# A change to a kernel

A Trainium2 kernel in raw Bass. Each change is traced through the code before it is run; then its result is given, and at the end why.

## The inputs

From the reference program:

~~~python
kernel_name = 'mk_decoder_preln_d2_seqx_r4_c74ec9'
~~~

The reference program's inputs, by name, type and shape:

~~~text
x: float32 [32, 112, 256]
ctx_768: float32 [32, 375, 192]
L0_attn_W_qk: float32 [256, 1024]
L0_attn_b_qk: float32 [1024]
L0_attn_W_v: float32 [256, 512]
L0_attn_b_v: float32 [512]
L0_attn_W_out: float32 [512, 256]
L0_attn_b_out: float32 [256]
L0_attn_ln_gamma: float32 [256]
L0_attn_ln_beta: float32 [256]
L0_xattn_Wq: float32 [256, 256]
L0_xattn_bq: float32 [256]
L0_xattn_Wk: float32 [256, 192]
L0_xattn_bk: float32 [256]
L0_xattn_Wv: float32 [256, 192]
L0_xattn_bv: float32 [256]
L0_xattn_Wo: float32 [256, 256]
L0_xattn_bo: float32 [256]
L0_ffn_gate_w: float32 [256, 8]
L0_ffn_gate_b: float32 [8]
L0_ffn_w1: float32 [8, 256, 1024]
L0_ffn_b1: float32 [8, 1024]
L0_ffn_w2: float32 [8, 1024, 256]
L0_ffn_b2: float32 [8, 256]
L1_attn_ln_g: float32 [256]
L1_attn_ln_b: float32 [256]
L1_attn_W_in: float32 [256, 1152]
L1_attn_b_in: float32 [1152]
L1_attn_W_out: float32 [512, 256]
L1_attn_b_out: float32 [256]
L1_attn_gamma_q: float32 [128]
L1_attn_beta_q: float32 [128]
L1_attn_gamma_k: float32 [128]
L1_attn_beta_k: float32 [128]
L1_xattn_norm_g: float32 [256]
L1_xattn_norm_b: float32 [256]
L1_xattn_tnorm_g: float32 [192]
L1_xattn_tnorm_b: float32 [192]
L1_xattn_Wq: float32 [256, 256]
L1_xattn_bq: float32 [256]
L1_xattn_Wk: float32 [192, 256]
L1_xattn_bk: float32 [256]
L1_xattn_Wv: float32 [192, 256]
L1_xattn_bv: float32 [256]
L1_ffn_router_w: float32 [8, 256]
L1_ffn_w1: float32 [8, 256, 512]
L1_ffn_w2: float32 [8, 512, 256]
~~~

## The kernel

This version passes the check below. Parts that the changes do not touch are left out, as marked.

~~~python
from contextlib import ExitStack
import numpy as np
import concourse.bass as bass
from concourse import mybir
ALU = mybir.AluOpType
ACT = mybir.ActivationFunctionType
F32 = mybir.dt.float32
AX_X = mybir.AxisListType.X
P = 128
EPS = 1e-5
GROUP = 4
ONE = 1
# ... lines 13 to 20 left out
class Chain:
    def __init__(self, eng, sem, before=0, length=None):
        self.eng, self.sem, self.before, self.length, self.n = eng, sem, before, length, 0
    def __call__(self, ins):
        self.n += 1
        ins.then_inc(self.sem, 1)
        self.eng.wait_ge(self.sem, self.before + self.n)
    def close(self):
        assert self.length == self.n, (self.length, self.n)
def decoder(nc, d, out):
    B, T, D = d["x"].shape
    NG = B // GROUP
    GT = GROUP * T
    KD = D // P
    NKV = d["ctx_768"].shape[1]
    DC = d["ctx_768"].shape[2]
    KB = 125
    NJ = NKV // KB
    C1 = DC - P
    XH, XD = 16, D // 16
# ... lines 41 to 44 left out
    E = 8
    SLOTS = 2 * P
    HALVES = (2 * B * T - E) // P + E
    PAIRED = HALVES // 2
    NT = PAIRED + E // 2
    ctx = ExitStack()
    with ctx:
        def sb(name, shape, dt=F32):
            return ctx.enter_context(nc.sbuf_tensor(name, shape, dt))
# ... lines 54 to 70 left out
        psum = ctx.enter_context(nc.psum_tensor("banks", [P, 8, 512], F32))
        bank = [psum[:, i, :] for i in range(8)]
        x = sb("x_res", [T, B, D])
        mv = sb("x_mean_var", [T, B, 2])
        rstd = sb("x_rstd", [T, B])
# ... lines 76 to 109 left out
        def first_stage(name, shape):
            return early.enter_context(nc.sbuf_tensor(name, shape, F32))
# ... lines 112 to 118 left out
        w.bo = first_stage("w_bo", [T, D])
# ... lines 120 to 184 left out
        with nc.Block() as block:
# ... lines 186 to 196 left out
            def _(pool):
# ... lines 198 to 201 left out
                for n in range(2):
                    wt = xa[n]
# ... lines 204 to 206 left out
            def _(dve):
# ... lines 208 to 212 left out
                dve.tensor_tensor(w.bo[:], w.bo[:], bank[0][0:T, 0:D], ALU.add)
# ... lines 214 to 256 left out
        def fold_dve(dve, fold_chain):
# ... lines 258 to 263 left out
            for k in range(KD):
# ... lines 265 to 267 left out
                for wt in (xa[1].wk, xa[1].wv):
                    fold(dve.tensor_scalar(wt[0:n, k, :], wt[0:n, k, :], xa[1].gb[0:n, 4 + k:5 + k], None,
                                           ALU.mult))
            fold.close()
        def bias_rows(pe, n, to, rows_ps):
            for at, bias in ((0, xa[n].bq), (D, xa[n].bk)):
                for m in range(KD):
                    last = pe.matmul(to[0:1, at + m * P:at + (m + 1) * P], bias[:, m:m + 1], ident[:],
                                     start=True, stop=True)
            last.then_inc(rows_ps, 1)
        def rows_by_head(act, by_head, ps, rows_ready):
            for n in range(2):
                turned = ps[0:1, n * D:(n + 1) * D].rearrange("o (p h d) -> o h d p", h=2, d=XD)
                for h in range(2):
                    act.activation(by_head[:, n, h, :].rearrange("o (d p) -> o d p", d=XD), turned[:, h],
                                   ACT.Copy).then_inc(rows_ready, 1)
        def bias_cols(pe, by_head, to, cols_ps):
            for n in range(2):
                for h in range(2):
                    last = pe.matmul(to[:, 2 * n + h:2 * n + h + 1], by_head[:, n, h, :], ident[0:1, 0:1],
                                     start=True, stop=True)
            last.then_inc(cols_ps, 1)
        def bias_by_head(act, n, ps):
            act.activation(xa[n].bq[:], ps[:, 0:2], ACT.Copy, scale=XD ** -0.5)
            act.activation(xa[n].bk[:], ps[:, 2:4], ACT.Copy)
        def weights_by_head(act, n):
            for k in range(2):
                for h in range(2):
                    keys = xa[n].wk[:, k, :].rearrange("c (p h d) -> c h d p", h=2, d=XD)
                    act.activation(xa[n].wkh[:, k, h, :].rearrange("c (d p) -> c d p", d=XD), keys[:, h], ACT.Copy)
                    queries = xa[n].wq[:, k, :].rearrange("c (p h d) -> c h d p", h=2, d=XD)
                    act.activation(xa[n].wqh[:, k, h, :].rearrange("c (d p) -> c d p", d=XD), queries[:, h],
                                   ACT.Copy, scale=XD ** -0.5)
        def mean_var(dve, chain, six, stats, tmp, width):
            chain(dve.tensor_tensor(tmp[:, 0, :], six[:, :, 1], six[:, :, 4], ALU.add))
            chain(dve.tensor_tensor(tmp[:, 1, :], six[:, :, 1], six[:, :, 4], ALU.subtract))
# ... lines 304 to 325 left out
        env.nc, env.d, env.B, env.T, env.D, env.NG, env.GT, env.KD = (
            nc, d, B, T, D, NG, GT, KD)
        env.NKV, env.DC, env.KB, env.NJ, env.C1, env.XH, env.XD, env.AH = (
            NKV, DC, KB, NJ, C1, XH, XD, AH)
        env.AD, env.E, env.bank, env.x, env.mv, env.rstd, env.ident, env.norm_tmp = (
            AD, E, bank, x, mv, rstd, ident, norm_tmp)
        env.stat6, env.scratch, env.w, env.xa, env.sem, env.count, env.start_counts = (
            stat6, scratch, w, xa, sem, count, start_counts)
        env.psum, env.XU, env.SU, env.HALF = psum, XU, SU, HALF
# ... lines 335 to 351 left out
                  gated_attention, lambda e: cross_attention(e, 1), lambda e: experts(e, 1)]
        for stage in stages[:LAST_STAGE]:
            stage(env)
            end_stage()
            if stage is self_attention:
                early.close()
def self_attention(e):
    nc, sem, bank, x, mv, rstd, ident, w = e.nc, e.sem, e.bank, e.x, e.mv, e.rstd, e.ident, e.w
# ... lines 360 to 372 stand in the diff
        def sb(name, shape):
            return st.enter_context(nc.sbuf_tensor(name, shape, F32))
        y_all = sb("sa_y", [T, B, D])
        y_mv = sb("sa_y_mv", [T, B, 2])
        y_rstd = sb("sa_y_rstd", [T, B])
# ... lines 378 to 384 stand in the diff
        mx = sb("sa_max", [T, 2, HU])
        prob = sb("sa_prob", [T, 2, HU, T])
        probT = sb("sa_probT", [T, 2, HU, T])
        total = sb("sa_total", [T, 2, 2, HU])
        oT = sb("sa_oT", [P, 2, 4, T])
        crows = sb("sa_ctx_rows", [e.KB, CROWS, e.NJ, e.DC])
        count, flag = e.count, sem
        std_asked, std_ready = flag("sa_std_asked"), flag("sa_std_ready")
        pre = flag("sa_pre")
        xn_ready = count("sa_xn_ready")
        xT_ps = count("sa_xT_ps")
        xT_ready = count("sa_xT_ready")
        q_ps, k_ps = count("sa_q_ps"), count("sa_k_ps")
        q_ready, k_ready = count("sa_q_ready"), count("sa_k_ready")
        v_ps = count("sa_v_ps")
        v_act, v_dve = count("sa_v_ready_act"), count("sa_v_ready_dve")
        s_ps = count("sa_scores_ps")
        mx_done = count("sa_max_done")
        shifted = count("sa_shifted")
        exp_done = count("sa_exp_done")
        pT_ps, pT_ready = count("sa_probT_ps"), count("sa_probT_ready")
        pv_ps = count("sa_pv_ps")
        summed, weighed = count("sa_summed"), count("sa_weighed")
        oT_ready = count("sa_oT_ready")
        y_ps, y_done = count("sa_y_ps"), count("sa_y_done")
# ... lines 410 to 421 stand in the diff
            def _(sp):
                for b in range(B):
                    sp.wait_ge(c_read, ONE + least(b - CROWS + 1))
                    rows_of = e.d["ctx_768"][b].rearrange("(j p) c -> p j c", p=e.KB)
                    for at in (slice(0, R16), slice(R16, e.KB)):
# ... lines 427 to 433 stand in the diff
                        pe.wait_ge(v_act if n == 0 else v_dve, ONE + g * 2)
                        for s in range(GROUP):
                            last = pe.transpose(to[:, s * T:(s + 1) * T], xn[:, s, n * P:(n + 1) * P],
                                                ident[0:T, 0:T])
                        last.then_inc(xT_ps, 1)
                    if j in ("q", "k"):
                        wt, done, ready, to = (w.q, q_ps, q_ready, JOB[0]) if j == "q" else \
                                              (w.k, k_ps, k_ready, JOB[1])
                        if n == 0:
# ... lines 443 to 450 stand in the diff
                        if n == 0:
                            pe.wait_ge(q_ready, ONE + g * 4 + 4)
                        elif n == 1:
# ... lines 454 to 464 stand in the diff
                        pe.wait_ge(k_ready, ONE + g * 4 + 4)
# ... lines 466 to 474 stand in the diff
                    last.then_inc(s_ps, 1)
                def turn_prob(g, u):
                    pe.wait_ge(weighed, ONE + g * UNITS + u + 1)
                    pe.wait_ge(pT_ready, ONE + g * UNITS + u)
# ... lines 479 to 534 stand in the diff
                        act.activation(qT[:, r, n, :], JOB[0][:, 0:GT], ACT.Identity,
                                       bias=w.bq[:, n:n + 1]).then_inc(q_ready, 1)
                    if j == "v" and n % 2 == 0:
                        act.wait_ge(v_ps, ONE + g * GROUP + n + 1)
                        act.wait_ge(pv_ps, ONE + least(g * UNITS - UNITS))
                        act.activation(v[:, r, n, :, 0:HD], JOB[0][0:T, :].rearrange("t (h e) -> t h e", e=HD),
                                       ACT.Copy).then_inc(v_act, 1)
                def exp(g, u):
                    act.wait_ge(shifted, ONE + g * UNITS + u + 1)
                    act.activation(prob[:, u % 2], prob[:, u % 2], ACT.Exp, scale=HD ** -0.5).then_inc(exp_done, 1)
                def copy_probT(g, u):
                    act.wait_ge(pT_ps, ONE + g * UNITS + u + 1)
                    act.wait_ge(pv_ps, ONE + least(g * UNITS + u - 1))
                    act.activation(probT[:, u % 2].rearrange("t a b -> t (a b)"), TURNED[0:T, 0:HU * T],
                                   ACT.Copy).then_inc(pT_ready, 1)
                def copy_oT(g, u):
                    s, part = divmod(u, 2)
# ... lines 552 to 588 stand in the diff
                        dve.tensor_scalar(kT[:, r, n, :], JOB[1][:, 0:GT], w.bk[:, n:n + 1], None,
                                          ALU.add).then_inc(k_ready, 1)
                    if j == "v" and n % 2 == 1:
                        dve.wait_ge(v_ps, ONE + g * GROUP + n + 1)
                        dve.wait_ge(pv_ps, ONE + least(g * UNITS - UNITS))
                        dve.tensor_copy(v[:, r, n, :, 0:HD], JOB[1][0:T, :].rearrange("t (h e) -> t h e", e=HD))\
# ... lines 595 to 602 stand in the diff
                    dve.wait_ge(pT_ps, ONE + least(g * UNITS + u - 1))
                    dve.tensor_tensor(prob[:, u % 2].rearrange("t (o i) k -> t o i k", o=2), sc,
                                      wide(m4.unsqueeze(3), 3, T), ALU.subtract).then_inc(shifted, 1)
                def weigh(g, u):
                    dve.wait_ge(exp_done, ONE + g * UNITS + u + 1)
                    dve.tensor_reduce(total[:, u % 2, 0, :], prob[:, u % 2], AX_X, ALU.add).then_inc(summed, 1)
                    dve.wait_ge(summed, ONE + (g * UNITS + u) * 2 + 1)
                    dve.reciprocal(total[:, u % 2, 1, :], total[:, u % 2, 0, :]).then_inc(summed, 1)
                    dve.wait_ge(summed, ONE + (g * UNITS + u) * 2 + 2)
                    dve.tensor_tensor(prob[:, u % 2], prob[:, u % 2], wide(total[:, u % 2, 1, :].unsqueeze(2), 2, T),
                                      ALU.mult).then_inc(weighed, 1)
# ... lines 614 to 620 stand in the diff
                def context_stats(g, s):
                    dve.wait_ge(c_loaded[s % CROWS], (g * (GROUP // CROWS) + s // CROWS) * 32 + 32)
                    dve.memset(e.scratch[:, s:s + 1], 0.0)
# ... lines 624 to 657 stand in the diff
        factors_ready, moved = flag("sa_factors_ready"), count("sa_moved")
        coef = sb("sa_coef", [T, 3, B])
        HALF = 2.0 ** -0.5
        wide_ready, rows_ps, rows_ready, cols_ps = (
            flag("sa_wide_ready"), flag("sa_rows_ps"), flag("sa_rows_ready"), flag("sa_cols_ps"))
        rows = sb("sa_bias_rows", [1, 2, 2, P])
        e.start_counts()
        with nc.Block() as block:
# ... lines 666 to 675 left out
            def _(act):
                e.make_rstd_act(act, y_std, y_asked, y_tmp)
                act.wait_ge(factors_ready, 1)
                with act.Fori(0, NG) as g:
                    for s in range(GROUP):
                        b = g * GROUP + s
                        one = bass.ds(b, 1)
                        act.activation(y_all[:, b, :], y_all[:, b, :], ACT.Identity, bias=coef[:, 2, one],
# ... lines 684 to 693 left out
            def _(dve):
# ... lines 695 to 698 left out
                chain(dve.scalar_tensor_tensor(out=coef[:, 1, :], in0=mv[:, :, 0], scalar=-HALF, in1=rstd[:],
                                               op0=ALU.mult, op1=ALU.mult))
                chain(dve.tensor_scalar(coef[:, 0, :], rstd[:], HALF, 1.0, ALU.mult, ALU.add))
# ... lines 702 to 704 left out
                with dve.Fori(0, NG) as g:
                    n = 3
                    link = Chain(dve, loop_chain, g * n, n)
                    yg = y_all[:, bass.ds(g * GROUP, GROUP), :]
                    xg = x[:, bass.ds(g * GROUP, GROUP), :]
# ... lines 710 to 716 left out
def context_writer(e, layer, first, n, tag, sb):
    nc, sem, bank, ident, d = e.nc, e.sem, e.bank, e.ident, e.d
    H, HD, KB, NJ, NKV, DC, C1, VH = e.XH, e.XD, e.KB, e.NJ, e.NKV, e.DC, e.C1, e.VH
    D = e.D
# ... lines 721 to 724 left out
    TURNED = 4 if layer == 0 else 2
# ... lines 726 to 728 left out
    ctxT = sb(tag + "ctxT", [P, TURNED, 2, NKV])
# ... lines 730 to 742 left out
    def least(m):
        return max(m, 0)
    def load(sp, i):
        r, b = i % LOADS, first + i
        if layer == 0:
            sp.wait_ge(v2_ps, ONE + least(i - LOADS + 1))
# ... lines 749 to 751 left out
        else:
            sp.wait_ge(cT_ps, ONE + least(2 * (i - LOADS + 1)))
# ... lines 754 to 781 left out
    def turn(pe, i):
        pe.wait_ge(cn_ready, ONE + i + 1)
        for k in range(2):
            pe.wait_ge(cT_ready, ONE + least(2 * i + k - 1))
# ... lines 786 to 789 left out
    def project(pe, i):
# ... lines 791 to 794 left out
        for m in range(2):
            pe.wait_ge(k_low, ONE + least(2 * i + m - 1))
            for k in range(2):
                last = pe.matmul(KEYS[m][:, 0:NKV], a.wkh[:, k, m, :], ctxT[:, i % TURNED, k, :],
                                 start=(k == 0), stop=(k == 1))
            last.then_inc(k_ps, 1)
        for js, to, done, ready in ((range(2), V01[i % 2], v01_ps, v01_ready),
                                    (range(2, NJ), V2[i % 2], v2_ps, v2_ready)):
            pe.wait_ge(ready, ONE + least(i - 1))
            for j in js:
                at = j % 2 * D
                for k in range(2):
                    last = pe.matmul(to[0:KB, at:at + D], ctxT[:, i % TURNED, k, j * KB:(j + 1) * KB],
# ... lines 808 to 820 left out
    def copy_cT(act, i):
        for k in range(2):
            act.wait_ge(cT_ps, ONE + 2 * i + k + 1)
            act.wait_ge(v2_ps, ONE + least(i - 1))
            act.activation(ctxT[:, i % TURNED, k, :], TURN[k][:, 0:NKV], ACT.Copy).then_inc(cT_ready, 1)
    def scalar(act, i):
# ... lines 827 to 842 left out
        act.activation(v[0:KB, i % 2, 0:2, :, 0:HD], V01[i % 2][0:KB, :].rearrange("p (c h e) -> p c h e", c=2, e=HD),
                       ACT.Copy).then_inc(v01_ready, 1)
    def presets(dve):
        dve.memset(v[:], 0.0).then_inc(preset, 1)
        dve.wait_ge(preset, 1)
        dve.memset(v[:, :, :, :, HD:VH], 1.0).then_inc(preset, 1)
# ... lines 849 to 855 left out
    def norm(dve, i):
        r = i % LOADS
        dve.wait_ge(ctx_loaded[r], 32 * (i // LOADS) + 32)
        for j in range(NJ):
            row = (first + i) * NJ + j
            last = dve.tensor_scalar(cnat[:, r, j, 0:DC], cnat[:, r, j, 0:DC], e.cmv[:, row, 0:1],
                                     e.crstd[:, row:row + 1], ALU.subtract, ALU.mult)
        last.then_inc(cn_ready, 1)
    def vector(dve, i):
# ... lines 865 to 870 left out
        for m in range(2):
            dve.wait_ge(k_high, ONE + 2 * i + m + 1)
            dve.scalar_tensor_tensor(halves[:, i % 2, m, 1, 0:NKV], KEYS[m][:, 0:NKV], a.bk[:, m:m + 1],
                                     halves[:, i % 2, m, 0, 0:NKV], ALU.add, ALU.subtract).then_inc(k_low, 1)
# ... lines 875 to 882 left out
def project_context(e):
    nc, sem, bank = e.nc, e.sem, e.bank
    B = e.B
    with ExitStack() as st:
        def sb(name, shape, dt=F32):
            return st.enter_context(nc.sbuf_tensor(name, shape, dt))
# ... lines 889 to 933 left out
def cross_attention(e, layer):
    nc, sem, psum, bank, x, mv, rstd, ident, d = e.nc, e.sem, e.psum, e.bank, e.x, e.mv, e.rstd, e.ident, e.d
    T, D, B, NG, KD, H, HD = e.T, e.D, e.B, e.NG, e.KD, e.XH, e.XD
    KB, NJ, NKV = e.KB, e.NJ, e.NKV
    HU, SU, HALF = e.XU, e.SU, e.HALF
    a = e.xa[layer]
    n_ = f"x{layer}_"
    ST = (bank[4], bank[5])
    PV, JOB = bank[6], bank[7]
    NU = GROUP * SU
    SS = SU * NJ
    VW, VH = P // HU, e.VH
# ... lines 946 to 953 left out
    with ExitStack() as st:
        def sb(name, shape, dt=F32):
            return st.enter_context(nc.sbuf_tensor(n_ + name, shape, dt))
# ... lines 957 to 960 left out
        xn = sb("xn", [T, D])
        xnT = sb("xnT", [P, KD, T])
# ... lines 963 to 974 left out
        if layer == 0:
            oT = sb("oT", [P, KD, T])
# ... lines 977 to 981 left out
        xn_ready, xT_ps, xT_ready = count("xn_ready"), count("xT_ps"), count("xT_ready")
        q_ps, q_ready, q_cut = count("q_ps"), count("q_ready"), count("q_cut")
# ... lines 984 to 987 left out
        oT_ps, oT_ready, y_ps = count("oT_ps"), count("oT_ready"), count("y_ps")
        def since(g, per_group, n):
            return max(g * per_group + n, 0) if type(g) is int else g * per_group + n
        def all_groups(eng, group):
            group(0, True, False)
            with eng.Fori(1, NG - 1) as g:
                group(g, False, False)
            group(NG - 1, False, True)
        e.start_counts()
        with nc.Block() as block:
            @block.sync
            def _(sp):
# ... lines 1000 to 1011 left out
                def load_values(g, s):
# ... lines 1013 to 1015 left out
                    sp.dma_start(v[:, r, 0:VROW],
                                 e.v_rows[bass.ds(b, 1)].rearrange("b p n -> p (b n)")).then_inc(v_loaded[r], 16)
# ... lines 1018 to 1032 left out
                def group(g, is_first, last):
                    for s in range(GROUP):
                        if s < GROUP - 2 or not last:
                            to = (g + (s + 2) // GROUP, (s + 2) % GROUP)
                            store_query(*to)
                            load_keys(*to, 0)
                            load_query(*to)
                            load_keys(*to, 1)
                            load_values(*to)
# ... lines 1042 to 1052 left out
            def _(pe):
                def job(g, s, j):
                    b = g * GROUP + s
                    if j == "xT":
                        pe.wait_ge(xn_ready, ONE + b + 1)
                        pe.wait_ge(q_ready, ONE + b)
# ... lines 1059 to 1065 left out
                    if j == "q":
                        pe.wait_ge(xT_ready, ONE + b + 1)
# ... lines 1068 to 1087 left out
                def exponent(g, i):
# ... lines 1089 to 1094 left out
                    to = ST[i % 2][0:KB, 0:HU * T]
# ... lines 1096 to 1103 left out
                def values(g, u):
                    s, q = divmod(u, SU)
                    if q == 0:
                        pe.wait_ge(v_loaded[s % 2], g * (8 * GROUP) + 16 * (s // 2 + 1))
                    pe.wait_ge(o4_ready, ONE + g * NU + u)
                    pe.wait_ge(exp_done, ONE + g * (NU * NJ) + (u + 1) * NJ)
                    for c in range(NJ):
                        for j in range(HU):
                            at = (c * H + q * HU + j) * VH
                            last = pe.matmul(PV[j * VW:(j + 1) * VW, 0:T], v[0:KB, s % 2, at:at + VW],
                                             probT[:, u % 2, c, j, :], start=(c == 0), stop=(c == NJ - 1))
                    last.then_inc(pv_ps, 1)
                def turn_back(g, s, made_next):
                    pe.wait_ge(o4_ready, ONE + g * NU + SU * (s + 1))
                    if made_next:
                        pe.wait_ge(q_ready, ONE + since(g, GROUP, s + 4))
# ... lines 1120 to 1132 left out
                def project(g, s):
                    pe.wait_ge(oT_ready, ONE + g * GROUP + s + 1)
                    for k in range(KD):
                        last = pe.matmul(JOB[0:T, 0:D], oT[:, k, :], a.wo[:, k, :], start=(k == 0), stop=(k == KD - 1))
                    last.then_inc(y_ps, 1)
                def group(g, is_first, last):
# ... lines 1139 to 1172 left out
            def _(act):
                e.make_rstd_act(act, std_ready, std_asked, e.norm_tmp)
                def copy_xT(g, s):
# ... lines 1176 to 1178 left out
                    act.activation(xnT[:].rearrange("p k t -> p (k t)"), JOB[:, 0:KD * T],
                                   ACT.Copy).then_inc(xT_ready, 1)
                def exp(g, i):
                    u, c = divmod(i, NJ)
                    act.wait_ge(st_ps, ONE + g * (NU * NJ) + i + 1)
                    act.wait_ge(pv_ps, ONE + since(g, NU, u - 1))
                    act.activation(probT[:, u % 2, c].rearrange("k h t -> k (h t)"), ST[i % 2][0:KB, 0:HU * T],
                                   ACT.Exp).then_inc(exp_done, 1)
                def copy_o4(g, u):
# ... lines 1188 to 1190 left out
                    act.activation(o4T[:, s % 2, q, :], PV[:, 0:T], ACT.Copy).then_inc(o4_ready, 1)
                def copy_oT(g, s):
                    act.wait_ge(oT_ps, ONE + g * GROUP + s + 1)
                    act.wait_ge(y_ps, ONE + since(g, GROUP, s))
                    act.activation(oT[:].rearrange("p k t -> p (k t)"), JOB[:, 0:KD * T],
                                   ACT.Copy).then_inc(oT_ready, 1)
                def group(g, is_first, last):
                    for i in range(NU * NJ):
                        u, c = divmod(i, NJ)
                        s, at = divmod(i, SS)
                        exp(g, i)
                        if c == 0 and (u > 1 or not is_first):
                            copy_o4(g, u - 2)
                        j = SLOT.get(at)
                        if j == "xT" and (s < GROUP - 2 or not last):
                            copy_xT(g, s + 2)
                        if j == "oT" and layer == 0 and (s >= 1 or not is_first):
                            copy_oT(g, s - 1)
                    if last:
                        copy_o4(g, NU - 2)
                        copy_o4(g, NU - 1)
                        if layer == 0:
                            copy_oT(g, GROUP - 1)
# ... lines 1214 to 1217 left out
            def _(pool):
# ... lines 1219 to 1223 left out
                def add_post(g, s):
                    b = g * GROUP + s
                    pool.wait_ge(xn_ready, ONE + b + 1)
                    pool.tensor_tensor(x[:, b, :], x[:, b, :], a.post[:], ALU.add).then_inc(x_post, 1)
                def group(g, is_first, last):
                    for u in range(NU):
                        s, q = divmod(u, SU)
                        if u + AHEAD < NU or not last:
                            make_diag(g, u + AHEAD)
                        if q == 1 and (s < GROUP - 2 or not last):
                            add_post(g, s + 2)
# ... lines 1235 to 1248 left out
            def _(dve):
# ... lines 1250 to 1253 left out
                def norm_x(g, s):
                    b = g * GROUP + s
                    dve.wait_ge(xT_ps, ONE + b)
                    dve.tensor_scalar(xn[:], x[:, b, :], mv[:, b, 0:1], rstd[:, bass.ds(b, 1)],
                                      ALU.subtract, ALU.mult).then_inc(xn_ready, 1)
                def split_q(g, s):
# ... lines 1260 to 1262 left out
                    dve.tensor_tensor(q_all[:], JOB[:, 0:KD * T].rearrange("p (m t) -> p m t", t=T),
                                      wide(a.bq[:].unsqueeze(2), 2, T), ALU.add).then_inc(q_ready, 1)
                    dve.wait_ge(q_ready, ONE + b + 1)
# ... lines 1266 to 1269 left out
                    dve.tensor_tensor(q_halves[:, r, :, 1], q_all[:], q_halves[:, r, :, 0], ALU.subtract).then_inc(q_cut, 1)
# ... lines 1271 to 1297 left out
                def group(g, is_first, last):
# ... lines 1299 to 1325 left out
def experts(e, layer):
    nc, sem, bank, x, mv, rstd, ident, d = e.nc, e.sem, e.bank, e.x, e.mv, e.rstd, e.ident, e.d
    T, D, B, NG, GT, KD, E = e.T, e.D, e.B, e.NG, e.GT, e.KD, e.E
# ... lines 1329 to 1333 left out
    SLOTS = e.SLOTS
    NS = SLOTS // P
    NT, PAIRED = e.NT, e.PAIRED
# ... lines 1337 to 1341 left out
    with ExitStack() as st:
        def sb(name, shape, dt=F32):
            return st.enter_context(nc.sbuf_tensor(n_ + name, shape, dt))
# ... lines 1345 to 1353 left out
        xn_ready, xT_ps, xT_ready = count("xn_ready"), count("xT_ps"), count("xT_ready")
# ... lines 1355 to 1358 left out
        with ExitStack() as inner:
            def tmp(name, shape, dt=F32):
                return inner.enter_context(nc.sbuf_tensor(n_ + name, shape, dt))
            xn = tmp("xn", [T, B, D])
# ... lines 1363 to 1380 left out
            own = tmp("own", [1, 2, NT, E])
# ... lines 1382 to 1392 left out
            with nc.Block() as block:
# ... lines 1394 to 1470 left out
                def _(dve):
# ... lines 1472 to 1541 left out
                    to, step = 0, 1
                    while step < E:
# ... lines 1544 to 1546 left out
                        to, step = 1 - to, 2 * step
# ... lines 1548 to 1601 left out
        def tile_sb(name, shape, dt=F32):
            return tiles_done.enter_context(nc.sbuf_tensor(n_ + name, shape, dt))
        x_slots = tile_sb("x_slots", [P, 2, NS, D])
        xT = tile_sb("xT", [P, 2, KD, SLOTS])
# ... lines 1606 to 1810 left out
def gated_attention(e):
    nc, sem, bank, x, mv, rstd, ident, w = e.nc, e.sem, e.bank, e.x, e.mv, e.rstd, e.ident, e.w
    T, D, B, NG, GT, KD = e.T, e.D, e.B, e.NG, e.GT, e.KD
    EE = 512
    NE = EE // P
    with ExitStack() as st:
        def sb(name, shape):
            return st.enter_context(nc.sbuf_tensor("ga_" + name, shape, F32))
# ... lines 1819 to 1823 left out
        xn = sb("xn", [T, GROUP, D])
        xn1 = sb("xn1", [T, GROUP, D])
        xnT = sb("xnT", [P, 2, KD, GT])
# ... lines 1827 to 1833 left out
        xn_ready, xT_ps, xT_ready = count("xn_ready"), count("xT_ps"), count("xT_ready")
# ... lines 1835 to 1837 left out
        v_ps, v_biased, v_ready = count("v_ps"), count("v_biased"), count("v_ready")
# ... lines 1839 to 1841 left out
        def least(n):
            return max(n, 0)
        e.start_counts()
        with nc.Block() as block:
            @block.tensor
            def _(pe):
# ... lines 1848 to 1875 left out
                def scores(g):
                    pe.wait_ge(qk_ready, ONE + g * 2 + 2)
                    for s in range(GROUP):
                        at = slice(s * T, (s + 1) * T)
                        last = pe.matmul(bank[3][0:T, at], kT[:, at], qT[:, at], start=True, stop=True)
                    last.then_inc(a_ps, 1)
# ... lines 1882 to 1892 left out
                def down(g, s, ms):
                    to = bank[s % 3]
# ... lines 1895 to 1899 left out
                def project(g):
                    down(g, 0, range(NE - 1))
                    down(g, 1, range(NE - 1))
                    down(g, 0, [NE - 1]).then_inc(y_ps, 1)
                    down(g, 1, [NE - 1]).then_inc(y_ps, 1)
                    if g + 1 < NG:
                        pe.wait_ge(z_ready, ONE + g + 2)
                    down(g, 2, range(NE)).then_inc(y_ps, 1)
                    pe.wait_ge(y_read, ONE + g * GROUP + 1)
                    down(g, 3, range(NE)).then_inc(y_ps, 1)
# ... lines 1910 to 1984 left out
            def _(dve):
# ... lines 1986 to 1988 left out
                def norm(g):
                    dve.wait_ge(xT_ps, ONE + g * KD)
                    for s in range(GROUP):
                        b = g * GROUP + s
                        dve.tensor_scalar(xn[:, s, :], x[:, b, :], mv[:, b, 0:1], rstd[:, b:b + 1],
                                          ALU.subtract, ALU.mult).then_inc(xn_ready, 1)
# ... lines 1995 to 2075 left out
~~~

## The check

Each version is built for the chip and then run in the instruction-level simulator with its race detector on. The run must end, and the outputs must be finite and agree with the reference within bounds. A version can fail by a data race, a semaphore race, a deadlock, NaN or inf, wrong values, a read of memory that it has not written, or a refusal by the build. The simulator fills memory that was never written with NaN and refuses most reads of bytes that still belong to an earlier tile.

## Change 1, to the kernel above

~~~diff
--- before.py
+++ after.py
@@ -360,13 +360,17 @@
     T, D, B, NG, GT, KD, H, HD = e.T, e.D, e.B, e.NG, e.GT, e.KD, e.AH, e.AD
     UNITS = GROUP * 2
     HU = H // 2
-    SCORE, SCW = (bank[0], bank[1]), 256
-    TURNED, PV, Y = bank[2], (bank[3], bank[6]), bank[7]
+    SCORE = (0, 6)
+    TURNED, PV = bank[2], bank[3]
     psum, PAIR = e.psum, 2
     JOB = (bank[4], bank[5])
-    PLAN = {1: (("xT", 0), ("xT", 1)),
+    Y = (0, 0, 1, 1)
+    FIRST = (("xT", 0), ("xT", 1), ("q", 0), ("k", 0), ("q", 1), ("k", 1), ("q", 2), ("k", 2), ("q", 3), ("k", 3),
+             ("v", 0), ("v", 1))
+    OWN = {0: ("v", 2), 1: ("v", 3)}
+    NEXT = {0: (("xT", 0),), 1: (("xT", 1),),
             2: (("q", 0), ("k", 0)), 3: (("q", 1), ("k", 1)), 4: (("q", 2), ("k", 2)), 5: (("q", 3), ("k", 3)),
-            6: (("v", 0), ("v", 1)), 7: (("v", 2), ("v", 3))}
+            6: (("v", 0),), 7: (("v", 1),)}
     CROWS = 2
     R16 = e.KB // 16 * 16
     with ExitStack() as st:
@@ -378,7 +382,7 @@
         y_tmp = sb("sa_y_tmp", [T, 3, B])
         y_stat = sb("sa_y_stat", [T, B, 6])
         xn = sb("sa_xn", [T, GROUP, D])
-        xnT = sb("sa_xnT", [P, KD, GT])
+        xnT = sb("sa_xnT", [P, 2, KD, GT])
         qT = sb("sa_qT", [P, 2, 4, GT])
         kT = sb("sa_kT", [P, 2, 4, GT])
         v = sb("sa_v", [T, 2, GROUP, H, HD])
@@ -410,12 +414,11 @@
         c_loaded, c_read = [flag(f"sa_ctx_loaded{r}") for r in range(CROWS)], count("sa_ctx_read")
         def least(n):
             return max(n, 0) if type(n) is int else n
-        def all_groups(eng, group):
-            group(0, 0, True, False)
-            with eng.Fori(0, NG // 2 - 1) as i:
-                group(i * 2 + 1, 1, False, False)
-                group(i * 2 + 2, 0, False, False)
-            group(NG - 1, 1, False, True)
+        def jobs_of(g, u):
+            own = [(g, *OWN[u])] if u in OWN else []
+            return own + ([(g + 1, *j) for j in NEXT[u]] if g + 1 < NG else [])
+        def unit(n):
+            return divmod(n, UNITS)
         e.start_counts()
         with nc.Block() as block:
             @block.sync
@@ -427,7 +430,8 @@
                         sp.dma_start(crows[at, b % CROWS], rows_of[at]).then_inc(c_loaded[b % CROWS], 16)
             @block.tensor
             def _(pe):
-                def job(g, r, j, n):
+                def job(g, j, n):
+                    r = g % 2
                     to = JOB[n % 2]
                     if j == "xT":
                         pe.wait_ge(xn_ready, ONE + g * GROUP + GROUP)
@@ -443,8 +447,10 @@
                             pe.wait_ge(xT_ready, ONE + g * KD + KD)
                         else:
                             pe.wait_ge(ready, ONE + g * 4 + n)
+                        if j == "q" and n % 2 == 1:
+                            pe.wait_ge(y_done, ONE + least((g - 1) * GROUP + n // 2 + 1))
                         for k in range(KD):
-                            last = pe.matmul(to[:, 0:GT], wt[:, k, n * P:(n + 1) * P], xnT[:, k, :],
+                            last = pe.matmul(to[:, 0:GT], wt[:, k, n * P:(n + 1) * P], xnT[:, r, k, :],
                                              start=(k == 0), stop=(k == KD - 1))
                         last.then_inc(done, 1)
                     if j == "v":
@@ -454,11 +460,14 @@
                             pe.wait_ge(k_ready, ONE + g * 4 + 4)
                         else:
                             pe.wait_ge(v_act if n == 2 else v_dve, ONE + g * 2 + 1)
+                        if n % 2 == 1:
+                            pe.wait_ge(y_done, ONE + least((g - 1) * GROUP + (3 if n == 1 else 4)))
                         for k in range(KD):
-                            last = pe.matmul(to[0:T, :], xnT[:, k, n * T:(n + 1) * T], w.v[:, k, :],
+                            last = pe.matmul(to[0:T, :], xnT[:, r, k, n * T:(n + 1) * T], w.v[:, k, :],
                                              start=(k == 0), stop=(k == KD - 1))
                         last.then_inc(v_ps, 1)
-                def scores(g, r, u):
+                def scores(g, u):
+                    r = g % 2
                     s, part = divmod(u, 2)
                     if u == 0:
                         pe.wait_ge(q_ready, ONE + g * 4 + 4)
@@ -466,9 +475,9 @@
                     pe.wait_ge(shifted, ONE + least(g * UNITS + u - 1))
                     for i in range(PAIR):
                         for odd in range(2):
-                            at = part * SCW + i * T
+                            at = i * T
                             p0 = HD * odd
-                            last = pe.matmul(SCORE[odd][0:T, at:at + T],
+                            last = pe.matmul(bank[SCORE[part] + odd][0:T, at:at + T],
                                              qT[p0:p0 + HD, r, PAIR * part + i, s * T:(s + 1) * T],
                                              kT[p0:p0 + HD, r, PAIR * part + i, s * T:(s + 1) * T],
                                              start=True, stop=True)
@@ -479,56 +488,58 @@
                     for i in range(HU):
                         last = pe.transpose(TURNED[0:T, i * T:(i + 1) * T], prob[:, u % 2, i, :], ident[0:T, 0:T])
                     last.then_inc(pT_ps, 1)
-                def values(g, r, u):
+                def values(g, u):
+                    r = g % 2
                     s, part = divmod(u, 2)
-                    if u == 0:
-                        pe.wait_ge(v_act, ONE + g * 2 + 2)
-                        pe.wait_ge(v_dve, ONE + g * 2 + 2)
+                    if part == 0:
+                        pe.wait_ge(v_dve if s % 2 else v_act, ONE + g * 2 + s // 2 + 1)
                     pe.wait_ge(pT_ready, ONE + g * UNITS + u + 1)
-                    pe.wait_ge(oT_ready, ONE + least(g * UNITS + u - 1))
+                    pe.wait_ge(oT_ready, ONE + g * UNITS + u)
                     for i in range(PAIR):
                         for odd in range(2):
-                            last = pe.matmul(PV[part][odd * HD:(odd + 1) * HD, i * T:(i + 1) * T],
+                            last = pe.matmul(PV[odd * HD:(odd + 1) * HD, i * T:(i + 1) * T],
                                              v[:, r, s, 2 * (PAIR * part + i) + odd, :],
                                              probT[:, u % 2, odd * PAIR + i, :], start=True, stop=True)
                     last.then_inc(pv_ps, 1)
                 def project(g, s):
+                    to = JOB[Y[s]]
+                    if s == 3:
+                        pe.wait_ge(v_dve, ONE + least(min(g + 1, NG - 1) * 2 + 1))
+                    elif g + 1 < NG:
+                        pe.wait_ge(k_ready if s == 2 else q_ready, ONE + (g + 1) * 4 + (1, 3, 4)[s])
                     pe.wait_ge(oT_ready, ONE + g * UNITS + 2 * s + 2)
                     pe.wait_ge(y_done, ONE + g * GROUP + s)
                     for k in range(4):
-                        last = pe.matmul(Y[0:T, 0:D], oT[:, s % 2, k, :], w.o[:, k, :],
+                        last = pe.matmul(to[0:T, 0:D], oT[:, s % 2, k, :], w.o[:, k, :],
                                          start=(k == 0), stop=(k == 3))
                     last.then_inc(y_ps, 1)
-                def group(g, r, is_first, last):
-                    for u in range(UNITS):
-                        first_job, second_job = PLAN.get(u, (None, None)) if not last else (None, None)
-                        turn_prob(g, u)
-                        if u + 1 < UNITS:
-                            scores(g, r, u + 1)
-                        elif not last:
-                            scores(g + 1, 1 - r, 0)
-                        if first_job:
-                            job(g + 1, 1 - r, *first_job)
-                        values(g, r, u)
-                        if second_job:
-                            job(g + 1, 1 - r, *second_job)
-                        if u % 2 == 0 and (u > 0 or not is_first):
-                            project(g, u // 2 - 1)
-                    if last:
-                        project(g, GROUP - 1)
-                for jobs in PLAN.values():
-                    for j in jobs:
-                        job(0, 0, *j)
-                scores(0, 0, 0)
-                all_groups(pe, group)
+                for j in FIRST:
+                    job(0, *j)
+                scores(0, 0)
+                scores(0, 1)
+                for n in range(NG * UNITS):
+                    g, u = unit(n)
+                    jobs = jobs_of(g, u)
+                    turn_prob(g, u)
+                    if n + 2 < NG * UNITS:
+                        scores(*unit(n + 2))
+                    for j in jobs[:1]:
+                        job(*j)
+                    values(g, u)
+                    for j in jobs[1:]:
+                        job(*j)
+                    if u % 2 == 0 and n > 0:
+                        project(*divmod(n // 2 - 1, GROUP))
+                project(NG - 1, GROUP - 1)
             @block.scalar
             def _(act):
                 e.make_rstd_act(act, std_ready, std_asked, e.norm_tmp)
-                def job(g, r, j, n):
+                def job(g, j, n):
+                    r = g % 2
                     if j == "xT":
                         act.wait_ge(xT_ps, ONE + g * KD + n + 1)
-                        act.wait_ge(v_ps, ONE + g * GROUP)
-                        act.activation(xnT[:, n, :], JOB[n][:, 0:GT], ACT.Copy).then_inc(xT_ready, 1)
+                        act.wait_ge(v_ps, ONE + least((g - 1) * GROUP))
+                        act.activation(xnT[:, r, n, :], JOB[n][:, 0:GT], ACT.Copy).then_inc(xT_ready, 1)
                     if j == "q":
                         act.wait_ge(q_ps, ONE + g * 4 + n + 1)
                         act.wait_ge(s_ps, ONE + least(g * UNITS - UNITS))
@@ -552,37 +563,32 @@
                     act.wait_ge(pv_ps, ONE + g * UNITS + u + 1)
                     act.wait_ge(y_ps, ONE + least(g * GROUP + s - 1))
                     act.activation(oT[:, s % 2, PAIR * part:PAIR * (part + 1), :].rearrange("p a b -> p (a b)"),
-                                   PV[part][:, 0:PAIR * T], ACT.Copy).then_inc(oT_ready, 1)
-                def group(g, r, is_first, last):
-                    for u in range(UNITS):
-                        copy_probT(g, u)
-                        if u + 1 < UNITS:
-                            exp(g, u + 1)
-                        elif not last:
-                            exp(g + 1, 0)
-                        if u > 0 or not is_first:
-                            copy_oT(g, u - 1)
-                        if not last:
-                            for j in PLAN.get(u, ()):
-                                job(g + 1, 1 - r, *j)
-                    if last:
-                        copy_oT(g, UNITS - 1)
-                for jobs in PLAN.values():
-                    for j in jobs:
-                        job(0, 0, *j)
+                                   PV[:, 0:PAIR * T], ACT.Copy).then_inc(oT_ready, 1)
+                for j in FIRST:
+                    job(0, *j)
                 exp(0, 0)
-                all_groups(act, group)
+                exp(0, 1)
+                for n in range(NG * UNITS):
+                    g, u = unit(n)
+                    if n > 0:
+                        copy_oT(*unit(n - 1))
+                    copy_probT(g, u)
+                    if n + 2 < NG * UNITS:
+                        exp(*unit(n + 2))
+                    for j in jobs_of(g, u):
+                        job(*j)
+                copy_oT(NG - 1, UNITS - 1)
             @block.vector
             def _(dve):
                 chain = Chain(dve, pre)
                 e.make_rstd_dve(dve, chain, std_ready, std_asked, mv, rstd[:], e.norm_tmp, False, e.stat6)
-                def norm(g):
+                def norm(g, s):
                     dve.wait_ge(xT_ps, ONE + g * KD)
-                    for s in range(GROUP):
-                        b = g * GROUP + s
-                        dve.tensor_scalar(xn[:, s, :], x[:, b, :], mv[:, b, 0:1], rstd[:, bass.ds(b, 1)],
-                                          ALU.subtract, ALU.mult).then_inc(xn_ready, 1)
-                def job(g, r, j, n):
+                    b = g * GROUP + s
+                    dve.tensor_scalar(xn[:, s, :], x[:, b, :], mv[:, b, 0:1], rstd[:, b:b + 1],
+                                      ALU.subtract, ALU.mult).then_inc(xn_ready, 1)
+                def job(g, j, n):
+                    r = g % 2
                     if j == "k":
                         dve.wait_ge(k_ps, ONE + g * 4 + n + 1)
                         dve.wait_ge(s_ps, ONE + least(g * UNITS - UNITS))
@@ -595,8 +601,8 @@
                            .then_inc(v_dve, 1)
                 def shift(g, u):
                     dve.wait_ge(s_ps, ONE + g * UNITS + u + 1)
-                    at = u % 2 * SCW
-                    sc = psum[0:T, 0:2, at:at + PAIR * T].rearrange("t o (i k) -> t o i k", k=T)
+                    at = SCORE[u % 2]
+                    sc = psum[0:T, at:at + 2, 0:PAIR * T].rearrange("t o (i k) -> t o i k", k=T)
                     m4 = mx[:, u % 2, :].rearrange("t (o i) -> t o i", o=2)
                     dve.tensor_reduce(m4, sc, AX_X, ALU.max).then_inc(mx_done, 1)
                     dve.wait_ge(mx_done, ONE + g * UNITS + u + 1)
@@ -614,7 +620,7 @@
                 def keep_y(g, s):
                     b = g * GROUP + s
                     dve.wait_ge(y_ps, ONE + b + 1)
-                    dve.tensor_tensor(y_all[:, b, :], Y[0:T, 0:D], w.bo[:], ALU.add).then_inc(y_done, 1)
+                    dve.tensor_tensor(y_all[:, b, :], JOB[Y[s]][0:T, 0:D], w.bo[:], ALU.add).then_inc(y_done, 1)
                     dve.wait_ge(y_done, ONE + b + 1)
                     dve.memset(e.scratch[0:T, s % GROUP:s % GROUP + 1], 0.0)
                     dve.bn_stats(y_stat[:, b, :], y_all[:, b, :])
@@ -624,34 +630,30 @@
                     for j in range(e.NJ):
                         last = dve.bn_stats(e.cstat[:, (g * GROUP + s) * e.NJ + j, :], crows[:, s % CROWS, j, :])
                     last.then_inc(c_read, 1)
-                def group(g, r, is_first, last):
-                    for u in range(UNITS):
-                        if u == 0 and not last:
-                            norm(g + 1)
-                        if u + 1 < UNITS:
-                            shift(g, u + 1)
-                        elif not last:
-                            shift(g + 1, 0)
-                        if u % 2 == 0:
-                            context_stats(g, u // 2)
-                        if u + 1 < UNITS:
-                            weigh(g, u + 1)
-                        elif not last:
-                            weigh(g + 1, 0)
-                        if not last:
-                            for j in PLAN.get(u, ()):
-                                job(g + 1, 1 - r, *j)
-                        if u % 2 == 1 and (u > 1 or not is_first):
-                            keep_y(g, u // 2 - 1)
-                    if last:
-                        keep_y(g, GROUP - 1)
-                norm(0)
-                for jobs in PLAN.values():
-                    for j in jobs:
-                        job(0, 0, *j)
+                for s in range(GROUP):
+                    norm(0, s)
+                for j in FIRST:
+                    job(0, *j)
+                for s in range(GROUP):
+                    norm(1, s)
                 shift(0, 0)
+                shift(0, 1)
                 weigh(0, 0)
-                all_groups(dve, group)
+                for n in range(NG * UNITS):
+                    g, u = unit(n)
+                    if u % 2 == 1 and n > 1:
+                        keep_y(*divmod(n // 2 - 1, GROUP))
+                    if n + 1 < NG * UNITS:
+                        weigh(*unit(n + 1))
+                    if n + 2 < NG * UNITS:
+                        shift(*unit(n + 2))
+                    if u % 2 == 0:
+                        context_stats(g, u // 2)
+                    if 2 <= u < 2 + GROUP and g + 2 < NG:
+                        norm(g + 2, u - 2)
+                    for j in jobs_of(g, u):
+                        job(*j)
+                keep_y(NG - 1, GROUP - 1)
         y_asked, y_std = flag("sa_y_std_asked"), flag("sa_y_std")
         ychain = flag("sa_y_chain")
         loop_chain = flag("sa_fin_chain")
~~~

### Trace

1. Hunks in order.
 - Constants: `SCORE = (0, 6)`, single `PV = bank[3]`, `Y = (0, 0, 1, 1)` indexing JOB (banks 4, 5), new tables FIRST, OWN, NEXT.
 - `xnT` gains a slot dimension of 2.
 - `all_groups` is replaced by `jobs_of` and `unit`, fully unrolled.
 - PE: `job` gains `y_done` waits, scores move to banks 0,1 or 6,7, `values` changes its v and oT waits, `project` gains bank waits, and scores run two units ahead.
 - ACT: xT copy waits on `v_ps` a group later, and copy_oT moves to the front of the iteration.
 - DVE: norm is per sample and a group earlier, shift runs two units ahead, and keep_y comes first.

2. Names and indices. `jobs_of(g,0)` gives (g,"v",2), (g+1,"xT",0), matching `job(g, j, n)`. FIRST covers xT, q0..3, k0..3, v0, v1 for group 0, and OWN supplies v2, v3. No printed use of SCW, PLAN or tuple PV/Y survives. Both `wt` matmuls and `w.v` matmuls use `xnT[:, r, ...]`, as does the ACT copy.

3. Score banks. Do scores(m) overwrite what shift still reads? scores(m) waits `shifted` >= ONE+m-1, so shift(m-2), the last reader of that parity's banks, is done. m=0 and m=1 give least()=0. shift reads `psum[0:T, at:at+2, ...]` with at=0 or 6, so banks 0,1 or 6,7, the banks written by `bank[SCORE[part] + odd]`. Old users of 6 and 7 (PV[1], Y) have moved. The odd halves use other rows of the array but a separate bank. Closed.

4. prob, two units ahead. shift(m) writes prob[m%2] after `pT_ps` >= ONE+m-1, so turn_prob(m-2) has read it. exp(m) waits shifted m+1, weigh(m) waits exp m+1, and turn_prob(m) waits weighed m+1. probT: copy_probT(m) waits pv_ps m-1, so values(m-2) is done. TURNED: turn_prob(m) waits pT_ready m. Closed.

5. Single PV. values(m) waits `oT_ready` >= ONE+m, so copy_oT(m-1) has read bank 3. copy_oT(m) waits pv_ps m+1. Does this cycle? ACT trip n runs copy_oT(n-1) first, needing only values(n-1) from PE trip n-1; then copy_probT(n) feeds values(n). No cycle.

6. Bank 4 (JOB[0]) in PE order within group g: v2(g), xT0(g+1), q0, Y0, q1, q2, Y1, q3, v0(g+1).
 - v2 waits v_act 2g+1 (v0 read); xT0(g+1) waits v_act 2g+2 (v2 read).
 - q0 waits xT_ready for both copies.
 - Y0 waits q_ready (g+1)*4+1; q1 waits y_done 4g+1 via `n // 2 + 1`.
 - q2 waits q_ready +2; Y1 waits q_ready +3; q3 waits y_done 4g+2.
 - v0 waits q_ready +4.
 Every write follows the previous read.

7. Bank 5 in PE order: Y3(g-1), v3(g), xT1(g+1), k0..k3, Y2(g), v1(g+1).
 - Y3(g-1) waits v_dve 2g+1, the read of v1(g).
 - v3(g) waits y_done (g-1)*4+4. xT1 waits v_dve 2g+2.
 - k0 waits xT_ready; k1..k3 wait k_ready.
 - Y2 waits k_ready (g+1)*4+4; v1(g+1) waits y_done 4g+3.
 For g=0, v1 and v3 reduce to ONE+0, and no Y precedes them.

8. Last group: `elif g + 1 < NG` drops the Y waits. Is Y0 ordered behind the v2 read of bank 4? Project needs oT_ready 8g+2, incremented by copy_oT(g,1) on ACT at trip u=2, after the v2 copy at u=0. The Trainium skill gives ScalarE as a strict FIFO (the TensorE page), so this later completion covers the earlier read. Y2 on bank 5 follows values(g,6), which waited v_dve 2g+2 itself. Y1 and Y3 follow y_done 4g+1 and 4g+3; Y3 also waits v_dve 2(NG-1)+1, already met. Closed.

9. v readiness: u=0 waits v_act 2g+1 (v0), u=2 v_dve 2g+1 (v1), u=4 v_act 2g+2 (v2), u=6 v_dve 2g+2 (v3). Exactly the sample each reads. v overwrite: pv_ps >= 8g-8 means group g-2 values are done, the same slot parity. That still holds for v2, v3 written later.

10. xnT: the copy for g waits v_ps (g-1)*4, all v jobs through group g-2, so slot g%2 is free; v2(g), v3(g) read the other slot than xT(g+1). q/k of g-2 precede those v jobs on PE. qT/kT for g+1 wait s_ps 8g, so scores of group g-1 are done.

11. xn single buffer: norm(g+2, s) at u=2..5 waits xT_ps (g+2)*2, the transposes of g+1 at u=0,1. norm(1) waits xT_ps 2. xT0(g+1) waits xn_ready 4(g+1)+4; at g=0, norm(1) precedes shift(0); at g=1, norm(2) ran in group 0. u-2 covers 0..3. Closed.

12. Deadlock, trip n=0: PE scores(0), scores(1), turn_prob(0) after weigh(0), which needs exp(0) after shift(0). PE then v2(0) (v_act 1, from preamble), values(0), xT0(1) waiting v_act 2; ACT reaches the v2 copy after copy_probT(0) and exp(2). exp(2) needs shift(2), which needs weigh(1) (exp(1) in preamble) and scores(2), already issued. Moves on.

13. Trip u=1: PE v3 waits y_done of Y3(g-1); DVE keep_y is first in its trip and Y3 was issued on PE at u=0. Skipped at n=1, where no wait is needed. xT1 waits v_dve 2g+2: DVE reaches v3 after weigh(2) and shift(3), whose scores(3) are issued before v3.

14. Trips u=3, 5, 7: q1, q3, v1 wait keep_y(g,0), (g,1), (g,2), each first in the same DVE trip; the project was at the previous even PE trip. That project needs copy_oT of the unit two back, first in the same-numbered ACT trip. At u=6, scores(g+1,0) waits q_ready/k_ready +4; q3 and k3 were issued at u=5 and their readers need only earlier PE work. No cycle. Final: project(NG-1,3) needs copy_oT(UNITS-1), issued after the ACT loop; keep_y(NG-1,3) ends DVE.

15. oT slots: copy_oT for sample S waits y_ps S-1, so project(S-2) has read; that project sits at PE trip 2S-2, before values(2S). Closed. total and mx keep their chain of waits and parity.

16. Space: xnT grows by KD*GT*4 bytes per partition, at most 4 KiB for KD=2 and GT<=512. Allocations elsewhere are left out, so the total cannot be formed.

17. Forecast: no fault found. The riskiest access is Y sharing the JOB banks, closed for ordinary groups by the `project` waits and the new `y_done` waits in `job`, and in the last group by oT_ready and `values`' v_dve wait. Left over are the unformed space total and the last-group Y0 ordering through ACT's FIFO. A pass is expected.

Verdict before the run: it passes the check (chance of passing: 87 in 100).

### Result

The version passed the check. It also gave the right result on a Trainium2 chip.

## Why change 1 passed

A near version failed with a data race:

~~~text
PsumBankConflict: PSUM bank conflict (core 0): DVE READ(banks) and the earlier PE WRITE(banks) both use PSUM bank 0, partitions 0-31, and nothing orders them: the earlier instruction is PE instruction #41 and engine DVE is only synchronized with PE instructions through #38.
Prior Instruction I-384 :  PE Matmult out=[dt.float32@banks_set+368:[[4096, 112], [1, 112]]] in=[dt.float32@sa_kT_set+1344:[[3584, 64], [1, 112]], dt.float32@sa_qT_set+1344:[[3584, 64], [1, 112]]] start_tensor_calc=True stop_tensor_calc=True tile_size=(64, 128) tile_position=(0, 0) 
[cut]
~~~

From that version to this one (the hunks that bear on the fault; 8 others are left out):

~~~diff
--- before.py
+++ after.py
@@ -361,8 +361,9 @@
     UNITS = GROUP * 2
     HU = H // 2
-    SCORE, SCW = (bank[0], bank[1]), 256
-    TURNED, PV, Y = bank[2], (bank[3], bank[6]), bank[7]
+    SCORE = (0, 6)
+    TURNED, PV = bank[2], bank[3]
     psum, PAIR = e.psum, 2
     JOB = (bank[4], bank[5])
+    Y = (0, 0, 1, 1)
     FIRST = (("xT", 0), ("xT", 1), ("q", 0), ("k", 0), ("q", 1), ("k", 1), ("q", 2), ("k", 2), ("q", 3), ("k", 3),
              ("v", 0), ("v", 1))
@@ -471,7 +476,7 @@
                     for i in range(PAIR):
                         for odd in range(2):
-                            at = part * SCW + i * T
+                            at = i * T
                             p0 = HD * odd
-                            last = pe.matmul(SCORE[odd][0:T, at:at + T],
+                            last = pe.matmul(bank[SCORE[part] + odd][0:T, at:at + T],
                                              qT[p0:p0 + HD, r, PAIR * part + i, s * T:(s + 1) * T],
                                              kT[p0:p0 + HD, r, PAIR * part + i, s * T:(s + 1) * T],
@@ -592,6 +602,6 @@
                 def shift(g, u):
                     dve.wait_ge(s_ps, ONE + g * UNITS + u + 1)
-                    at = u % 2 * SCW
-                    sc = psum[0:T, 0:2, at:at + PAIR * T].rearrange("t o (i k) -> t o i k", k=T)
+                    at = SCORE[u % 2]
+                    sc = psum[0:T, at:at + 2, 0:PAIR * T].rearrange("t o (i k) -> t o i k", k=T)
                     m4 = mx[:, u % 2, :].rearrange("t (o i) -> t o i", o=2)
                     dve.tensor_reduce(m4, sc, AX_X, ALU.max).then_inc(mx_done, 1)
~~~

In change 1, PE runs `scores` two units ahead, with the guard `pe.wait_ge(shifted, ONE + least(g * UNITS + u - 1))`. So `scores` of unit m+1 may run while `shift` of unit m reads. This is safe because `SCORE = (0, 6)` gives even units banks 0 and 1 and odd units banks 6 and 7; the wait then orders each write behind the last read of its own parity.

The near version kept both parities in banks 0 and 1, separated only by `at = part * SCW + i * T`. Its message fits unit 1: `banks_set+368` is 256 + 112, and `sa_kT_set+1344` is 3 * 448, block `PAIR * part + i` = 3. PE #41 is therefore the i = 1, odd = 0 matmul of `scores(0, 1)`. DVE knew PE only through #38, likely the end of `scores(0, 0)` read by `shift(0, 0)`; the message does not name the DVE instruction.

The deciding rule is in the Trainium skill's PSUM page and the message: two engines must be ordered per bank and quadrant, disjoint columns included.

The original kernel shared those banks safely: `turn_prob`, waiting on `weighed`, preceded the next `scores`.

Moving Y onto JOB frees bank 7, and the single PV frees bank 6. The Y waits in `project` and the `y_done` waits in `job` order the sharing of the JOB banks; in the last group, where `project` skips the Y waits for s = 0 to 2, `oT_ready` and the `v_dve` wait in `values` do it, as step 8 says.

The trace in hindsight. The forecast was right. Step 3 decided it: reads and writes of one parity meet in banks 0,1 or 6,7, and the `shifted` wait covers that parity. Steps 5 to 8 closed the shared PV and Y banks.

Step 14 is false: "copy_oT of the unit two back, first in the same-numbered ACT trip". `project(g, 0)` runs at u = 2 and needs `oT_ready` ONE + 8g + 2, so its latest copy is unit 1, one back, issued in ACT trip 2. The absence of a cycle stands.

Two smaller slips change nothing. Step 1 says the xT copy waits on `v_ps` "a group later"; the new wait asks for a count one group lower, as step 10 has it. Step 5 says `copy_oT(n-1)` needs "only values(n-1)"; it also waits on `y_ps`, for a project that an earlier PE trip issues.

Step 16 left the space total open because allocations are left out; the build settles that. Step 17 ranked Y above the score banks, where the near version actually broke.

To carry over. When a producer is moved a unit further ahead of its reader, check whether the two units share a PSUM bank and quadrant, not just whether their columns differ; a wait that frees the slot two units back does not order the neighbour.
